# A change to a kernel

A Trainium2 kernel in raw Bass. Each change is traced through the code before it is run; then its result is given, and at the end why.

## The inputs

From the reference program:

~~~python
kernel_name = 'mk_gnn_resnorm_d1_gnn_r8_4d3c3c'
~~~

The reference program's inputs, by name, type and shape:

~~~text
x: float32 [6250, 256]
src: int32 [206250]
dst: int32 [206250]
L0_gnn_W_gc: float32 [256, 256]
L0_gnn_b_gc: float32 [256]
L0_gnn_W_res: float32 [256, 256]
L0_gnn_b_res: float32 [256]
L0_gnn_Wg: float32 [256, 64]
L0_gnn_bg: float32 [64]
L0_gnn_w1: float32 [64, 256, 512]
L0_gnn_b1: float32 [64, 512]
L0_gnn_w2: float32 [64, 512, 256]
L0_gnn_b2: float32 [64, 256]
L0_gnn_gamma: float32 [256]
L0_gnn_beta: float32 [256]
~~~

## The kernel

This version passes the check below. Parts that the changes do not touch are left out, as marked.

~~~python
from contextlib import ExitStack
import concourse.bass as bass
from concourse import mybir
ALU = mybir.AluOpType
ACT = mybir.ActivationFunctionType
AX = mybir.AxisListType
F32 = mybir.dt.float32
F32R = mybir.dt.float32r
BF16 = mybir.dt.bfloat16
I32 = mybir.dt.int32
U32 = mybir.dt.uint32
ds = bass.ds
P = 128
# ... lines 14 to 20 stand in the diff
WB = 8
OHB = 4
NOWHERE = 1 << 20
SC = 8
def gnn_kernel(nc, x, src, dst, W_gc, b_gc, W_res, b_res, Wg, bg, w1, b1, w2, b2, gamma, beta, out):
    N, D = x.shape
    E = src.shape[0]
    NEXP = Wg.shape[1]
    H = w1.shape[2]
    K, HK = D // P, H // P
    NB = -(-N // P)
    NPAD = NB * P
    TAIL = N - (NB - 1) * P
# ... lines 34 to 40 stand in the diff
    NSG = EPAD // (P * SC)
    NWT = -(-(NB * P // WN) // P)
    WPB = P // WN
    BPB = WPB // WB
    WV = WN * NB
    LROWS = CAP + P
    NSLOT = NEXP * LROWS
    TMAX = (2 * N + NEXP * (P - 1)) // P + 1
# ... lines 49 to 51 left out
    BPG = 8
    NFG = (NB - 1) // BPG
# ... lines 54 to 60 stand in the diff
    srcpad = nc.dram_tensor("srcpad", (PADROWS, ROW), I32, kind="Internal").ap()
    dstpad = nc.dram_tensor("dstpad", (PADROWS, ROW), I32, kind="Internal").ap()
# ... lines 63 to 66 left out
    with ExitStack() as ctx:
        def sb(name, shape, dt=F32):
            return ctx.enter_context(nc.sbuf_tensor(name, shape, dt))
        def sem(name):
            return ctx.enter_context(nc.semaphore(name))
        with nc.sbuf_tensor("parts_r", [P, NB * 2 * D], F32R) as parts_r:
            parts = parts_r[:, :].rearrange("p (b d) -> p b d", b=NB)
        big = sb("big", [P, NB * 2 * D])
        G = big[:, :].rearrange("p (b d) -> p b d", b=NB)
# ... lines 76 to 85 left out
        def part(at, words):
            return work[:, at:at + words]
# ... lines 88 to 101 left out
        spare = part(A1 + NROW, NROW // 2).bitcast(BF16)
# ... lines 103 to 105 left out
        dst_w = part(A2, NWT * P).bitcast(I32).rearrange("p (t c) -> p t c", t=NWT)
# ... lines 107 to 109 left out
        hi_w = part(0, NWT * P).bitcast(I32).rearrange("p (t c) -> p t c", t=NWT)
        padlist = part(A2, NSLOT // P * 4).bitcast(I32).rearrange("p (r c) -> p r c", c=4)
# ... lines 112 to 114 left out
        assert A1 + NROW + NROW // 2 <= A2 and A3 + 2 * PADS <= AW and 2 * (HB1 + HB2) <= OHW and NWT * P <= A2
        piece = [part(s * BLK7 * D, BLK7 * D).rearrange("p (b d) -> p b d", b=BLK7) for s in range(2)]
        slow_sums = part(0, NB * D).rearrange("p (b d) -> p b d", b=NB)
        slow_rows = part(AW, SC * D).rearrange("p (c d) -> p c d", c=SC)
        slow_hot = part(AW + SC * D, SC * P).rearrange("p (c n) -> p c n", c=SC)
        assert SC * (D + P) <= OHW and 2 * BLK7 <= NB
        w1s = part(0, RING * K * H).rearrange("p (s k h) -> p s k h", s=RING, k=K)
# ... lines 122 to 129 stand in the diff
        T3 = T2 + 2 * H
        hs = part(T3, 2 * H).rearrange("p (s h) -> p s h", s=2)
        T4 = T3 + 2 * H
        yo = part(T4, RING * D).rearrange("p (s d) -> p s d", s=RING)
        T5 = T4 + RING * D
        b1_s = work[0:NEXP, T5:T5 + H]
        assert T5 + H <= AW + OHW and T5 >= AW and FB + RING * (HK + 1) * D <= NB * 2 * D
        NWIN = NWT * P
# ... lines 138 to 140 left out
        src_lo = edge[:, 0:EW // 2].bitcast(BF16).rearrange("p (g c) -> p g c", g=NHG)
# ... lines 142 to 153 left out
        ident = sb("ident", [P, P])
        onesf = sb("onesf", [P, P])
# ... lines 156 to 160 left out
        below = sb("below", [P, 3, NWT])
        signs = sb("signs", [P, 5, NWT])
        row_w = sb("row_w", [P, NWT], I32)
        edge_w = sb("edge_w", [P, NWT], I32)
        deg_w = sb("deg_w", [P, WN, NWT])
# ... lines 166 to 168 left out
        Wg_s = sb("Wg_s", [P, K, NEXP])
# ... lines 170 to 173 left out
        rs_out = sb("rs_out", [P, NB])
        rs_in = sb("rs_in", [P, 2 * NWT])
# ... lines 176 to 188 stand in the diff
        top8 = sb("top8", [P, 2, 8])
        top8i = sb("top8i", [P, 2, 8], U32)
        expert = sb("expert", [P, 2, 2, 2])
        both = sb("both", [P, 2, 2, NEXP], BF16)
        before = sb("before", [P, 2, NEXP], BF16)
# ... lines 194 to 204 left out
        lt = sb("lt", [P, RING, 4], I32)
# ... lines 206 to 210 left out
        inv = sb("inv", [P, BPG])
        eps_c = sb("eps_c", [P, 1])
# ... lines 213 to 219 stand in the diff
        turned_ps = [bank[6 + m].rearrange("p (t n) -> p t n", t=4) for m in range(2)]
        built_ps = [banks[:, 2 * s:2 * s + 2, :] for s in range(2)]
        agg_ps = [bank[4], bank[5]]
        slow_ps = bank[5]
        xT_ps = bank[6].rearrange("p (b k n) -> p b k n", b=2, k=K)
        logit_ps = bank[7][:, 0:2 * NEXP].rearrange("p (b e) -> p b e", b=2)
        rank_ps = bank[7][:, 2 * NEXP:4 * NEXP].rearrange("p (b e) -> p b e", b=2)
        tx_ps = [bank[i][:, 0:K * P].rearrange("p (k n) -> p k n", k=K) for i in (0, 1)]
        h_ps = [bank[i] for i in (2, 3)]
        hT_ps = [bank[i].rearrange("p (k n) -> p k n", k=HK) for i in (6, 7)]
        y_ps = [bank[i][:, 0:D] for i in (4, 5)]
        sum_ps, sq_ps = bank[6][:, 0:D], bank[7][:, 0:D]
        src_in, feats_in, weights_in, bases_in, pads_out = sem("src_in"), sem("feats_in"), sem("weights_in"), sem("bases_in"), sem("pads_out")
        tails_set, lists_set, lists_out, y_zeroed = sem("tails_set"), sem("lists_set"), sem("lists_out"), sem("y_zeroed")
        iotas, consts, b1_in = sem("iotas"), sem("consts"), sem("b1_in")
# ... lines 235 to 242 stand in the diff
        digits_ready, digits_turned, edges_ready = sem("digits_ready"), sem("digits_turned"), sem("edges_ready")
        deg_ready, deg_placed, general_ready, blocks_ready = sem("deg_ready"), sem("deg_placed"), sem("general_ready"), sem("blocks_ready")
        piece_ready, piece_out = sem("piece_ready"), [sem("piece_out0"), sem("piece_out1")]
        slow_edges_in, slow_rows_in, slow_hot_ready, slow_summed, slow_used = (
            sem("slow_edges_in"), sem("slow_rows_in"), sem("slow_hot_ready"), sem("slow_summed"), sem("slow_used"))
        slow_res_in, slow_added, slow_res_out = sem("slow_res_in"), sem("slow_added"), sem("slow_res_out")
        onehot_ready, built, evacuated, summed, x_made, res_in = (
            sem("onehot_ready"), sem("built"), sem("evacuated"), sem("summed"), sem("x_made"), [sem("res_in0"), sem("res_in1")])
        x_turned, xT_ready = sem("x_turned"), sem("xT_ready")
        logits_done, both_ready, gap_ready, egap_ready = sem("logits_done"), sem("both_ready"), sem("gap_ready"), sem("egap_ready")
        ranks_done, slots_ready = sem("ranks_done"), sem("slots_ready")
        list_out = [sem("list_out0"), sem("list_out1")]
        x_out = [sem("x_out0"), sem("x_out1")]
        x_in = sem("x_in")
        tables, tables_col, tiles_ready, b1_turned, b1_ready = (
# ... lines 258 to 264 stand in the diff
        y_in = [sem("y_in0"), sem("y_in1")]
        y_summed, sum_done = sem("y_summed"), sem("sum_done")
        centred, squared, sq_done, sq_used = sem("centred"), sem("squared"), sem("sq_done"), sem("sq_used")
        root_ready, var_ready, f_in, f_ready, f_used = (
            sem("root_ready"), sem("var_ready"), [sem("f_in0"), sem("f_in1")], sem("f_ready"), sem("f_used"))
        lnvar_ready, lnroot_ready, out_ready, out_done = sem("lnvar_ready"), sem("lnroot_ready"), sem("out_ready"), sem("out_done")
# ... lines 271 to 275 left out
        def blocks(a, b0, n):
            return a[b0 * P:(b0 + n) * P, :].rearrange("(b p) d -> p b d", p=P)
        def blocks_of(j):
            return 1 if isinstance(j, int) and j == NPAIR else 2
        def rows_of(j):
            return TAIL if isinstance(j, int) and j == NPAIR else P
# ... lines 282 to 288 stand in the diff
            sp.dma_start(bases_i[:, 0:NROW - 1], dst[0:(NROW - 1) * ROW].rearrange("(r c) -> r c", c=ROW)[:, 0:1].rearrange("r c -> c r"),
                         allow_slow_non_contiguous=True).then_inc(bases_in, 16)
            sp.dma_start(bases_i[:, NROW - 1:NROW], dst[(NROW - 1) * ROW:(NROW - 1) * ROW + 1].rearrange("(p c) -> p c", p=1)).then_inc(bases_in, 16)
            sp.wait_ge(tails_set, 1)
            sp.dma_start(src_i[0:EREST, EC:EC + 1], src[EC * P:E].rearrange("(p c) -> p c", c=1)).then_inc(src_in, 16)
            sp.dma_start(G[:, 0:NB - 1, D:2 * D], blocks(x, 0, NB - 1)).then_inc(feats_in, 16)
            sp.dma_start(G[0:TAIL, NB - 1, D:2 * D], x[(NB - 1) * P:N, :]).then_inc(feats_in, 16)
            for m, (a, flat) in enumerate(((dst, dst_flat), (src, src_flat))):
# ... lines 297 to 301 left out
            sp.wait_ge(consts, 1)
            n = N * 2 // P
            sp.dma_start(ytab[0:n * P, :].rearrange("(p r) d -> p r d", p=P),
# ... lines 305 to 313 stand in the diff
                for j in range(NPC):
                    sp.wait_ge(piece_ready, j + 1)
                    sp.dma_start(blocks(htab, j * BLK7, BLK7), piece[j % 2]).then_inc(piece_out[j % 2], 16)
                with sp.Fori(0, NSG) as g:
                    sp.wait_ge(slow_used, g + 1)
                    sp.dma_start(slow_src[:, :], src_flat[ds(g * (P * SC), P * SC)].rearrange("(p c) -> p c", p=P)).then_inc(slow_edges_in, 16)
                    sp.dma_start(slow_dst[:, :], dst_flat[ds(g * (P * SC), P * SC)].rearrange("(p c) -> p c", p=P)).then_inc(slow_edges_in, 16)
                with sp.Fori(0, NB) as b:
                    sp.dma_start(fblk, restab[ds(b * P, P), :]).then_inc(slow_res_in, 16)
                    sp.wait_ge(slow_added, b + 1)
                    sp.dma_start(restab[ds(b * P, P), :], fblk).then_inc(slow_res_out, 16)
# ... lines 325 to 327 left out
            def load_res(j, s, nb):
                sp.dma_start(res_buf[s][:, 0:nb, :], restab[ds(j * (2 * P), nb * P), :].rearrange("(b p) d -> p b d", p=P)).then_inc(res_in[s], 16)
# ... lines 330 to 336 stand in the diff
                for s in range(2):
                    store_x(i * 2 + s, s, 2)
# ... lines 339 to 345 left out
            sp.dma_start(F[:, :, :], blocks(xtab, 0, NB)).then_inc(x_in, 16)
# ... lines 347 to 349 left out
            last = sp.value_load(last_i[0:1, 0:1], min_val=1, max_val=TMAX)
            with sp.Fori(0, TLOOP // RING) as i:
                for s in range(RING):
                    t = i * RING + s
                    with sp.If(t < last + 1):
# ... lines 355 to 358 left out
                        sent, used, at = sp.to_reg(i * 16 + 16), sp.to_reg(t + 1), sp.snap(e * LROWS + j * P)
# ... lines 360 to 362 left out
                        sp.dma_start(lt[:, s, :], lists[ds(at, P), :]).then_inc(list_in[s], 16)
                        with sp.If(j == 0):
                            sp.dma_start(w1s[:, ds(ws, 1), :, :].rearrange("p s k h -> p (s k) h"),
                                         w1[ds(e, 1), :, :].rearrange("e (k p) h -> p (e k) h", p=P)).then_inc(w_in[s], 16)
                            sp.dma_start(w2s[:, ds(ws, 1), :, :].rearrange("p s k d -> p (s k) d"),
                                         w2[ds(e, 1), :, :].rearrange("e (k p) d -> p (e k) d", p=P)).then_inc(w_in[s], 16)
                            sp.dma_start(b2s[:, ds(ws, 1), :].rearrange("p s d -> p (s d)"),
                                         b2[ds(e, 1), :].to_broadcast([P, D])).then_inc(w_in[s], 16)
                        with sp.Else():
                            sp.sem_inc(w_in[s], 48)
# ... lines 373 to 378 left out
            with sp.Fori(0, NFG // 2) as i:
                for s in range(2):
                    sp.wait_ge(y_summed, i * 2 + (s + 1))
                    sp.dma_start(ybuf[:, s].rearrange("p b k d -> p b (k d)"),
                                 yv[ds(i * 2 + s, 1)].rearrange("g p b e -> p (g b) e")).then_inc(y_in[s], 16)
# ... lines 384 to 403 left out
        def _(pool):
# ... lines 405 to 412 left out
            for t in range(NWT):
                pool.indirect_dma_start(found[:, t, :], None, dstpad, bass.IndirectOffsetOnAxis(ap=row_w[:, t:t + 1], axis=0)).then_inc(found_in, 16)
            pool.wait_ge(edge_ready, 1)
            for ends, flat, done in ((dst_w, dst_flat, dst_w_in), (src_w, src_flat, src_w_in)):
                for t in range(NWT):
                    pool.indirect_dma_start(ends[:, t, :], None, flat.rearrange("(n o) -> n o", o=1),
                                            bass.IndirectOffsetOnAxis(ap=edge_w[:, t:t + 1], axis=0)).then_inc(done, 16)
            pool.wait_ge(general_ready, 1)
            is_general = pool.value_load(general[0:1, 0:1], min_val=0, max_val=1)
            with pool.If(is_general > 0):
                for s in range(2):
                    pool.wait_ge(piece_out[s], 16 * sum(j % 2 == s for j in range(NPC)))
# ... lines 425 to 443 left out
            with pool.Fori(0, NPAIR // 2) as i:
# ... lines 445 to 450 left out
            last = pool.value_load(last_i[0:1, 0:1], min_val=1, max_val=TMAX)
            def fetch(t, i, s):
                with pool.If(t < last + 1):
                    listed, turned = pool.to_reg(i * 16 + 16), pool.to_reg(t + 1)
# ... lines 455 to 463 stand in the diff
                    t = i * RING + s
                    with pool.If(t < last):
                        done = pool.to_reg(t + 3)
                        pool.wait_ge(tiles_ready, 1)
                        pool.wait_ge(y_ready, done)
# ... lines 469 to 475 stand in the diff
                q = P if g < NFG else TAIL
                pool.tensor_tensor(v, v, gb_s[0:q, 1, :].unsqueeze(1).to_broadcast([q, n, D]), ALU.add).then_inc(f_ready, 1)
        @block.scalar
        def _(act):
            for m, w in enumerate((W_gc, W_res)):
                act.dma_start(Wx_s[:, :, m, :], w.rearrange("(k p) n -> p k n", p=P)).then_inc(weights_in, 16)
            act.dma_start(Wg_s[:, :, :], Wg.rearrange("(k p) n -> p k n", p=P)).then_inc(weights_in, 16)
            for tile, v in ((bias_x[:, 0, :], b_gc), (bias_x[:, 1, :], b_res), (bg_s[:, :], bg),
                            (gb_s[:, 0, :], gamma), (gb_s[:, 1, :], beta)):
                act.dma_start(tile, v.unsqueeze(0).to_broadcast([P, v.shape[0]])).then_inc(weights_in, 16)
# ... lines 486 to 538 stand in the diff
            is_general = act.value_load(general[0:1, 0:1], min_val=0, max_val=1)
            with act.If(is_general > 0):
                act.wait_ge(deg_clipped, 3)
                nc.scalar.activation(rs_in[:, 0:NB], degs[:, 1, :], ACT.Sqrt).then_inc(deg_root, 1)
            def evacuate(n, h, i):
# ... lines 544 to 546 left out
                act.wait_ge(built, n * BPB + (i + OHB + 1))
                nc.scalar.copy(counts[h][:, :, i * WB * WN:(i + 1) * WB * WN].rearrange("p b (h w) -> p h w b", h=2),
                               built_ps[i % 2][:, :, 0:WB * WV // 2].rearrange("p h (w b) -> p h w b", b=NB)).then_inc(evacuated, 1)
            def turn_x(j, nb):
                act.wait_ge(x_turned, j + 1)
                nc.scalar.copy(xTp[:, 0:nb], xT_ps[:, 0:nb]).then_inc(xT_ready, 1)
# ... lines 553 to 579 left out
            nc.scalar.copy(b1T[:, :, :], bank[7][:, 0:HK * NEXP].rearrange("p (k e) -> p k e", k=HK)).then_inc(b1_ready, 1)
            act.wait_ge(tiles_ready, 1)
            act.drain()
            last = act.value_load(last_i[0:1, 0:1], min_val=1, max_val=TMAX)
# ... lines 584 to 590 stand in the diff
                e = act.snap((code >> CE) & (NEXP - 1))
                act.wait_ge(tile_done, t + (RING - 1))
                act.wait_ge(b1_ready, 1)
                act.wait_ge(hT_done, t + 3)
                for k in range(HK):
                    nc.scalar.activation(h1[:, s % 2, k, :], hT_ps[s % 2][:, k, :], ACT.Gelu,
                                         bias=b1T[:, k, ds(e, 1)]).then_inc(h1_ready, 1)
            turned(0, 0)
            turned(1, 1)
            with act.Fori(0, TLOOP // RING) as i:
# ... lines 601 to 615 left out
            nc.scalar.activation(scale[:, :], mean[:, :], ACT.Sqrt, bias=eps_c[:, :]).then_inc(root_ready, 1)
# ... lines 617 to 619 left out
                nc.scalar.activation(inv[0:q, 0:n], moments[0:q, 0:n, 1], ACT.Sqrt, bias=eps_c[0:q, :]).then_inc(lnroot_ready, 1)
        @block.tensor
# ... lines 622 to 631 stand in the diff
            pe.wait_ge(bases_float, 1)
            for m in range(2):
                last = pe.matmul(bases_ps[:, m, :], onesf[0:1, :], bases_f[:, m * (NROW // 2):(m + 1) * (NROW // 2)], start=True, stop=True)
            last.then_inc(bases_ready, 1)
            def count(g, s):
                pe.wait_ge(hist_ready, g + 1)
                for c in range(HC):
# ... lines 639 to 672 stand in the diff
                    if t > 0:
                        pe.wait_ge(edges_ready, 2 * (t // 4 - 1) + m + 1)
                    for q in range(min(4, NWT - t)):
                        last = pe.transpose(turned_ps[m][:, q, :], v[:, t + q, :], ident[:, :])
                    last.then_inc(digits_turned, 1)
            pe.wait_ge(deg_ready, 1)
            for h in range(2):
                for s in range(WN):
                    pe.matmul(small[:, h * 32:h * 32 + NWT], pick[:, h * WN + s, :], deg_w[:, s, :], start=(s == 0), stop=(s == WN - 1))
            pe.matmul(small[0:1, 64:65], held[:, :], onesf[:, 0:1], start=True, stop=True).then_inc(deg_placed, 1)
            pe.wait_ge(general_ready, 1)
            is_general = pe.value_load(general[0:1, 0:1], min_val=0, max_val=1)
            with pe.If(is_general > 0):
                with pe.Fori(0, NSG) as g:
# ... lines 687 to 689 left out
                    with pe.Fori(0, NB) as b:
# ... lines 691 to 694 left out
                        for c in range(SC):
                            last = pe.matmul(slow_ps[:, D:D + 1], slow_hot[:, c, :], onesf[:, 0:1], start=(c == 0), stop=(c == SC - 1))
                        last.then_inc(slow_summed, 1)
            def build(n, i):
                pe.wait_ge(general_ready, 1)
                pe.wait_ge(onehot_ready, n * BPB + (i + 1))
                pe.wait_ge(evacuated, n * BPB + (i + 1))
                for w in range(WB):
                    at = (w % 4) * WV
                    last = pe.matmul(built_ps[i % 2][:, w // 4, at:at + WV], oh_lo[i % OHB][:, :, w], oh_v[i % OHB][:, :, w], start=True, stop=True)
                last.then_inc(built, 1)
            def add_up(n, h, q):
                if q == 0:
                    pe.wait_ge(general_ready, 1)
                    pe.wait_ge(evacuated, n * BPB + (BPB + 2))
                    pe.wait_ge(x_made, n + 1)
                for b in quarter(q):
                    if isinstance(n, int) and n == 0 and (b == quarter(q)[0] or b % BLK7 == 0):
                        pe.wait_ge(split, b // BLK7 + 1)
                    last = pe.matmul(agg_ps[h], counts[h][:, b, :], parts[:, b, :], start=(b == 0), stop=(b == NB - 1))
                if q == 3:
                    last.then_inc(summed, 1)
# ... lines 717 to 775 left out
            for k in range(HK):
                m = pe.transpose(bank[7][:, k * NEXP:(k + 1) * NEXP], b1_s[:, k * P:(k + 1) * P], ident[0:NEXP, 0:NEXP])
            m.then_inc(b1_turned, 1)
            pe.wait_ge(tables_col, 2)
            pe.matmul(bank[2][0:NEXP, 0:1], tri_eq[0:NEXP, 0:NEXP], cntc[:, 1:2], start=True, stop=True).then_inc(tables, 1)
            pe.wait_ge(tables_col, 3)
            pe.matmul(bank[2][0:1, 0:TMAX], onesf[0:NEXP, 0:1], ended[:, 0:TMAX], start=True, stop=True)
            pe.matmul(bank[3][0:1, 0:TMAX], cntc[:, 1:2], ended[:, 0:TMAX], start=True, stop=True)
            pe.matmul(bank[5][0:1, 0:TMAX], cntc[:, 3:4], ended[:, 0:TMAX], start=True, stop=True)
            pe.matmul(bank[6][0:1, 0:1], cntc[:, 1:2], onesf[0:NEXP, 0:1], start=True, stop=True).then_inc(tables, 1)
            pe.wait_ge(tiles_ready, 1)
            pe.wait_ge(b1_ready, 1)
# ... lines 788 to 797 stand in the diff
                return pe.snap(code & (RING - 1)), pe.snap((code >> CE) & (RING - 1))
            def layer1(t, i, s, ws):
# ... lines 800 to 803 left out
                for k in range(K):
                    m = pe.matmul(h_ps[s % 2][:, :], xT[:, s % 2, k, :], w1s[:, ds(ws, 1), k, :].rearrange("p s h -> p (s h)"),
                                  start=(k == 0), stop=(k == K - 1))
# ... lines 807 to 862 left out
        def _(dve):
# ... lines 864 to 866 left out
            dve.memset(G[:, NB - 1, D:2 * D], 0.0).then_inc(tails_set, 1)
# ... lines 868 to 879 left out
            for m in range(3):
                dve.tensor_scalar(below[:, m, :], first_w[:, :], m - 0.5, None, ALU.add)
            dve.tensor_scalar(iota[:, P:192], iota[:, 0:192 - P], float(P), None, ALU.add)
            dve.tensor_scalar(ident[:, :], iota[:, 0:P], pcol[:, :], None, ALU.is_equal)
# ... lines 884 to 891 stand in the diff
            dve.sem_inc(tx_ready, 2)
            dve.sem_inc(h1_ready, 2 * HK)
            dve.sem_inc(hs_ready, 2)
            dve.sem_inc(y_summed, 2)
# ... lines 896 to 901 left out
            src_g = src_i.rearrange("p (g c) -> p g c", g=NHG)
            digit_g = digit_i.rearrange("p (g c) -> p g c", g=NHG)
# ... lines 904 to 911 left out
            def count(g, s):
                dve.wait_ge(hist_used, g + 1)
# ... lines 914 to 947 stand in the diff
            dve.tensor_scalar(tri_b[:, :], iota[:, 0:P], pcol[:, :], None, ALU.is_gt)
            dve.tensor_scalar(tri_eq[:, :], iota[:, 0:P], pcol[:, :], None, ALU.is_ge)
            for m in range(4):
                dve.tensor_scalar(pcols[:, m:m + 1], pcol[:, :], float(WN), float(m % WN - (m // WN) * P), ALU.mult, ALU.add)
# ... lines 952 to 961 stand in the diff
            dve.tensor_tensor(rel_w, dst_w, first_w[:, :].unsqueeze(2).to_broadcast([P, NWT, P]), ALU.subtract)
            dve.drain()
# ... lines 964 to 972 stand in the diff
            dve.drain().then_inc(deg_ready, 1)
            dve.wait_ge(deg_placed, 1)
            dve.tensor_scalar(rs_in[:, :].rearrange("p (t h) -> p h t", h=2), small[:, 0:64].rearrange("p (h t) -> p h t", h=2)[:, :, 0:NWT],
                              1.0, None, ALU.max).then_inc(deg_clipped, 1)
            dve.tensor_scalar(general_f[:, :], small[0:1, 64:65], 2.0 * E, None, ALU.is_lt)
# ... lines 978 to 992 stand in the diff
            dve.drain()
            is_general = dve.value_load(general[0:1, 0:1], min_val=0, max_val=1)
            with dve.If(is_general > 0):
                for j in range(NPC):
                    if j >= 2:
                        dve.wait_ge(piece_out[j % 2], 16 * (j // 2))
                    b = slice(j * BLK7, (j + 1) * BLK7)
                    dve.tensor_tensor(piece[j % 2], parts[:, b, 0:D].bitcast(F32), parts[:, b, D:2 * D].bitcast(F32), ALU.add
                                      ).then_inc(piece_ready, 1)
                for s in range(2):
                    dve.wait_ge(piece_out[s], 16 * sum(j % 2 == s for j in range(NPC)))
# ... lines 1004 to 1021 left out
                dve.wait_ge(deg_root, 3)
                dve.reciprocal(rs_in[:, 0:NB], rs_in[:, 0:NB])
                dve.drain()
                with dve.Fori(0, NB) as b:
                    dve.wait_ge(slow_res_in, b * 16 + 16)
                    dve.scalar_tensor_tensor(fblk, slow_sums[:, ds(b, 1), :].rearrange("p b d -> p (b d)"), rs_in[:, ds(b, 1)], fblk,
                                             ALU.mult, ALU.add).then_inc(slow_added, 1)
                dve.memset(edge_v, -1.0)
                dve.drain()
            def one_hots(n, i):
                first = n * WPB + i * WB
                dve.wait_ge(built, n * BPB + (i + 1))
# ... lines 1034 to 1036 left out
            def make_x(n, j, s, h, half):
# ... lines 1038 to 1041 left out
                at, rs = pair_x[s][:, h, :], rs_in[:, ds(n, 1)]
                dve.scalar_tensor_tensor(at, agg_ps[h][:, 0:D], rs, res_buf[s][:, h, :], ALU.mult, ALU.add)
                dve.drain()
                dve.scalar_tensor_tensor(at, agg_ps[h][:, D:2 * D], rs, at, ALU.mult, ALU.add).then_inc(x_made, 1)
            def choose(j, s, nb, valid):
# ... lines 1047 to 1054 left out
                dve.tensor_tensor(gap[:, s, 0:nb], top8[:, 0:nb, 1], top8[:, 0:nb, 0], ALU.subtract).then_inc(gap_ready, 1)
# ... lines 1056 to 1100 left out
            def step(j, s, half):
                after, first = j - 1, isinstance(j, int) and j == 0
# ... lines 1103 to 1180 left out
            last = dve.value_load(last_i[0:1, 0:1], min_val=1, max_val=TMAX)
# ... lines 1182 to 1185 left out
            def result(t, i, s):
# ... lines 1187 to 1192 left out
                dve.tensor_scalar(yo[:, s, :], yo[:, s, :], lt[:, s, 2:3].bitcast(F32), None, ALU.mult).then_inc(y_ready, 1)
# ... lines 1194 to 1204 left out
            for g in range(NFG + 1):
# ... lines 1206 to 1210 left out
                dve.tensor_tensor(Fg, Fg, ybuf[0:q, g % 2, 0:n, 1], ALU.add).then_inc(y_summed, 1)
# ... lines 1212 to 1214 left out
            for g in range(NFG + 1):
                q, n = (P, BPG) if g < NFG else (TAIL, 1)
                Fg = F[0:q, g * BPG:g * BPG + n, :]
                dve.tensor_tensor(Fg, Fg, mean[0:q, :].unsqueeze(1).to_broadcast([q, n, D]), ALU.subtract).then_inc(centred, 1)
            dve.wait_ge(sq_done, 1)
            dve.tensor_scalar(mean[:, :], sq_ps, 1.0 / N, None, ALU.mult).then_inc(var_ready, 1)
# ... lines 1221 to 1225 left out
            for g in range(NFG + 1):
# ... lines 1227 to 1231 left out
                dve.tensor_tensor(Fg, Fg, fbuf[0:q, g % 2, 0:n], ALU.add).then_inc(f_used, 1)
# ... lines 1233 to 1265 left out
~~~

## The check

Each version is built for the chip and then run in the instruction-level simulator with its race detector on. The run must end, and the outputs must be finite and agree with the reference within bounds. A version can fail by a data race, a semaphore race, a deadlock, NaN or inf, wrong values, a read of memory that it has not written, or a refusal by the build. The simulator fills memory that was never written with NaN and refuses most reads of bytes that still belong to an earlier tile. The race detector takes semaphore waits and drains, with what follows from them, as order. Queue order serves between TensorE's matmuls and transposes, except in the row-tile case below; on another engine it does not order a compute instruction's write after an earlier compute instruction's read, whatever the distance. It also counts as data races, when nothing orders them, two engines on one PSUM bank and 32-partition quadrant, reads included; two matmuls from different row tiles of one tiling mode into one bank and quadrant; and two Pool instructions in which different Q7 cores both read or both write the same 16 partitions, the cores being counted from each operand's start partition. A wait on an engine's compute instruction covers its earlier compute instructions. Most reads of SBUF or PSUM bytes last written under another tensor's name are refused, padding included.

## Change 1, to the kernel above

~~~diff
--- before.py
+++ after.py
@@ -14,7 +14,7 @@
 CAP = 1024
 EPS = 1e-5
 RING = 8
-XS = 4
+AHEAD = 6
 HC = 16
 ROW = 256
 WN = 2
@@ -34,7 +34,6 @@
     EC = E // P
     EREST = E - EC * P
     NHG = -(-(EC + 1) // HC)
-    LEAD = 7
     NROW = -(-E // ROW)
     PADROWS = -(-(NROW * ROW + P) // (P * SC)) * (P * SC) // ROW
     EPAD = PADROWS * ROW
@@ -54,7 +53,7 @@
     BLK7 = 7
     NPC = NB // BLK7
     assert NB % BLK7 == 0 and (NB - 1) % (2 * BPG) == 0 and NPAIR * 2 + 1 == NB and NPAIR % 2 == 0
-    assert NHG % 2 == 1 and NROW % 2 == 0 and BPB == 2 * OHB and NB - NWT == 24 and WV * 4 <= 512
+    assert NHG % 2 == 1 and NROW % 2 == 0 and BPB == 2 * OHB and NB % 2 == 1 and NHG // 2 >= NB and WV * 4 <= 512
     restab = nc.dram_tensor("restab", (NPAD, D), F32, kind="Internal").ap()
     xtab = nc.dram_tensor("xtab", (NPAD, D), F32, kind="Internal").ap()
     htab = nc.dram_tensor("htab", (NPAD, D), F32, kind="Internal").ap()
@@ -122,8 +121,8 @@
         w2s = big[:, FB:FB + RING * HK * D].rearrange("p (s k d) -> p s k d", s=RING, k=HK)
         b2s = big[:, FB + RING * HK * D:FB + RING * (HK + 1) * D].rearrange("p (s d) -> p s d", s=RING)
         T0 = RING * K * H
-        xg = part(T0, XS * D).rearrange("p (s d) -> p s d", s=XS)
-        T1 = T0 + XS * D
+        xg = part(T0, RING * D).rearrange("p (s d) -> p s d", s=RING)
+        T1 = T0 + RING * D
         xT = part(T1, 2 * D).rearrange("p (s k n) -> p s k n", s=2, k=K)
         T2 = T1 + 2 * D
         h1 = part(T2, 2 * H).rearrange("p (s k n) -> p s k n", s=2, k=HK)
@@ -176,13 +175,13 @@
         pair_mem = sb("pair_mem", [P, 4 * D])
         pair_x = [pair_mem[:, s * 2 * D:(s + 1) * 2 * D].rearrange("p (b d) -> p b d", b=2) for s in range(2)]
         fblk = pair_mem[:, 0:D]
-        fT = pair_mem[:, D:2 * D].rearrange("p (k n) -> p k n", k=K)
         bias_x = pair_mem[:, 2 * D:4 * D].rearrange("p (m d) -> p m d", m=2)
         mean, scale = pair_mem[:, 0:D], pair_mem[:, D:2 * D]
         res_mem = sb("res_mem", [P, 4 * D])
         res_buf = [res_mem[:, s * 2 * D:(s + 1) * 2 * D].rearrange("p (b d) -> p b d", b=2) for s in range(2)]
         Wx_s = res_mem[:, :].rearrange("p (k m d) -> p k m d", k=K, m=2)
         xTp = sb("xTp", [P, 2, K, P])
+        fT = [xTp[:, s] for s in range(2)]
         picks = sb("picks", [P, 2, 2, 2, NEXP])
         ranked = sb("ranked", [P, 2, 2, NEXP])
         logit = sb("logit", [P, 2, NEXP])
@@ -213,7 +212,7 @@
         banks = ctx.enter_context(nc.psum_tensor("banks", [P, 8, 512], F32))
         bank = [banks[:, i, :] for i in range(8)]
         hist_ps = bank[0][:, 0:NB]
-        gc_ps, res_ps = bank[1][:, 0:D], bank[2][:, 0:D]
+        prod_ps = [bank[1], bank[2]]
         fT_ps = bank[3][:, 0:K * P].rearrange("p (k n) -> p k n", k=K)
         bases_ps = banks[:, 4:6, 0:NROW // 2]
         small = bank[4]
@@ -235,8 +234,9 @@
         hist_ready, hist_used, hist_done = sem("hist_ready"), sem("hist_used"), sem("hist_done")
         deg_clipped, deg_root, rs_ready = sem("deg_clipped"), sem("deg_root"), sem("rs_ready")
         f_staged, fT_summed, fT_ready = sem("f_staged"), sem("fT_summed"), sem("fT_ready")
-        multiplied, gc_copied, res_added, res_out = sem("multiplied"), sem("gc_copied"), sem("res_added"), sem("res_out")
-        scaled, split = sem("scaled"), sem("split")
+        bias_ready, multiplied, prod_copied = sem("bias_ready"), sem("multiplied"), sem("prod_copied")
+        res_out = [sem(f"res_out{j}") for j in range(NPC)]
+        upper_ready, split = sem("upper_ready"), sem("split")
         bases_float, bases_ready, rows_counted, row_ready = sem("bases_float"), sem("bases_ready"), sem("rows_counted"), sem("row_ready")
         found_in, found_counted, edge_ready = sem("found_in"), sem("found_counted"), sem("edge_ready")
         dst_w_in, src_w_in, window_counted = sem("dst_w_in"), sem("src_w_in"), sem("window_counted")
@@ -258,7 +258,7 @@
             sem("tables"), sem("tables_col"), sem("tiles_ready"), sem("b1_turned"), sem("b1_ready"))
         list_in = [sem(f"list_in{s}") for s in range(RING)]
         y_out = [sem(f"y_out{s}") for s in range(RING)]
-        xg_in = [sem(f"xg_in{s}") for s in range(XS)]
+        xg_in = [sem(f"xg_in{s}") for s in range(RING)]
         w_in = [sem(f"w_in{s}") for s in range(RING)]
         tx_done, tx_ready, h_done, hs_ready, hT_done, h1_ready, tile_done, y_ready = (
             sem("tx_done"), sem("tx_ready"), sem("h_done"), sem("hs_ready"), sem("hT_done"), sem("h1_ready"), sem("tile_done"), sem("y_ready"))
@@ -282,7 +282,8 @@
         def quarter(q):
             return range(q * NB // 4, (q + 1) * NB // 4)
         NW = 16 * 8
-        B_FOUND, B_WINDOW = 8, NB - NWT
+        B_ROWS, B_FOUND, B_WINDOW = (0, 8), (18, 6), (34, -(-NWT // 2))
+        G_ROW, G_EDGE = 13, 29
         @block.sync
         def _(sp):
             sp.dma_start(src_i[:, 0:EC], src[0:EC * P].rearrange("(p c) -> p c", p=P)).then_inc(src_in, 16)
@@ -305,9 +306,10 @@
                          zeros[:, :].unsqueeze(1).to_broadcast([P, n, D])).then_inc(y_zeroed, 16)
             sp.dma_start(ytab[n * P:2 * N, :], zeros[0:2 * N - n * P, :]).then_inc(y_zeroed, 16)
             for j in range(NPC):
-                sp.wait_ge(res_added, (j + 1) * BLK7 + 1)
-                sp.dma_start(blocks(restab, j * BLK7, BLK7), G[:, j * BLK7:(j + 1) * BLK7, D:2 * D]).then_inc(res_out, 16)
-            sp.wait_ge(res_out, 16 * NPC)
+                sp.wait_ge(prod_copied, (j + 1) * BLK7 + 2)
+                sp.dma_start(blocks(restab, j * BLK7, BLK7), G[:, j * BLK7:(j + 1) * BLK7, D:2 * D]).then_inc(res_out[j], 16)
+            for j in range(NPC):
+                sp.wait_ge(res_out[j], 16)
             sp.wait_ge(general_ready, 1)
             is_general = sp.value_load(general[0:1, 0:1], min_val=0, max_val=1)
             with sp.If(is_general > 0):
@@ -330,7 +332,7 @@
             def store_x(j, s, nb):
                 sp.wait_ge(x_made, j * 2 + (nb + 2))
                 sp.dma_start(xtab[ds(j * (2 * P), nb * P), :].rearrange("(b p) d -> p b d", p=P), pair_x[s][:, 0:nb, :]).then_inc(x_out[s], 16)
-            sp.wait_ge(gc_copied, NB + 1)
+            sp.wait_ge(prod_copied, NB + 2)
             for s in range(2):
                 load_res(s, s, 2)
             with sp.Fori(0, NPAIR // 2 - 1) as i:
@@ -455,9 +457,9 @@
                     pool.wait_ge(tiles_ready, 1)
                     pool.wait_ge(list_in[s % RING], listed)
                     pool.wait_ge(tx_done, turned)
-                    pool.indirect_dma_start(xg[:, s % XS, :], None, xtab, bass.IndirectOffsetOnAxis(ap=lt[:, s % RING, 0:1], axis=0)
-                                            ).then_inc(xg_in[s % XS], 16)
-            for t in range(XS):
+                    pool.indirect_dma_start(xg[:, s % RING, :], None, xtab, bass.IndirectOffsetOnAxis(ap=lt[:, s % RING, 0:1], axis=0)
+                                            ).then_inc(xg_in[s % RING], 16)
+            for t in range(AHEAD):
                 fetch(t, 0, t)
             with pool.Fori(0, TLOOP // RING) as i:
                 for s in range(RING):
@@ -469,7 +471,7 @@
                         pool.indirect_dma_start(ytab, bass.IndirectOffsetOnAxis(ap=lt[:, s, 1:2], axis=0), yo[:, s, :], None,
                                                 bounds_check=2 * N - 1, oob_is_err=False
                                                 ).then_inc(y_out[s], 16)
-                    fetch(t + XS, i + (s + XS) // RING, s + XS)
+                    fetch(t + AHEAD, i + (s + AHEAD) // RING, s + AHEAD)
             for g in range(NFG + 1):
                 pool.wait_ge(f_in[g % 2], 16 * (g // 2 + 1))
                 v, n = (fbuf[:, g % 2], BPG) if g < NFG else (fbuf[0:TAIL, g % 2, 0:1], 1)
@@ -486,53 +488,88 @@
             def count_below(signs_out, ends, threshold, total):
                 nc.scalar.activation(signs_out, ends, ACT.Sign, bias=threshold, scale=-1.0, accum_out=total)
             nc.scalar.preload_act_table(ACT.Sign)
+            def stage_feats(b):
+                if not isinstance(b, int) or b > 0:
+                    act.wait_ge(fT_summed, b)
+                nc.scalar.copy(fblk, G[:, ds(b, 1), D:2 * D].rearrange("p b d -> p (b d)")).then_inc(f_staged, 1)
+            def turn_feats(b, s):
+                act.wait_ge(fT_summed, b + 1)
+                nc.scalar.copy(fT[s], fT_ps).then_inc(fT_ready, 1)
+            def copy_product(b, s):
+                act.wait_ge(multiplied, b + 1)
+                nc.scalar.copy(G[:, ds(b, 1), :].rearrange("p b d -> p (b d)"), prod_ps[s]).then_inc(prod_copied, 1)
+            def feats_step(b, s):
+                if not isinstance(b, int) or b > 0:
+                    copy_product(b - 1, 1 - s)
+                if not isinstance(b, int) or b + 1 < NB:
+                    turn_feats(b + 1, 1 - s)
+                if not isinstance(b, int) or b + 2 < NB:
+                    stage_feats(b + 2)
+            def share(b, first, n):
+                return range((b - first) * NWT // n, (b - first + 1) * NWT // n)
+            act.wait_ge(feats_in, 32)
+            stage_feats(0)
+            turn_feats(0, 0)
+            stage_feats(1)
             act.wait_ge(bases_ready, 1)
-            act.wait_ge(consts, 1)
-            for t in range(NWT):
-                at = (spare[:, 0:NROW].rearrange("p (h r) -> p h r", h=2), banks[:, 1:3, 0:NROW // 2], banks[:, 6:8, 0:NROW // 2])[t % 3]
-                count_below(at, bases_ps, below[:, 0, t:t + 1], signs[:, 0, t:t + 1])
-                if t % 3 == 2:
-                    act.drain()
+            first, n = B_ROWS
+            for b in range(first, first + n):
+                feats_step(b, b % 2)
+                for t in share(b, first, n):
+                    at = (spare[:, 0:NROW].rearrange("p (h r) -> p h r", h=2), banks[:, 6:8, 0:NROW // 2])[t % 2]
+                    count_below(at, bases_ps, below[:, 0, t:t + 1], signs[:, 0, t:t + 1])
+                    if t % 2 == 1:
+                        act.drain()
             act.drain().then_inc(rows_counted, 1)
-            def feats_block(b):
-                act.wait_ge(fT_summed, b + 1)
-                nc.scalar.copy(fblk, G[:, ds(b, 1), D:2 * D].rearrange("p b d -> p (b d)")).then_inc(f_staged, 1)
-                act.wait_ge(fT_summed, b + 2)
-                nc.scalar.copy(fT[:, :, :], fT_ps).then_inc(fT_ready, 1)
-                act.wait_ge(multiplied, b + 1)
-                nc.scalar.copy(G[:, ds(b, 1), 0:D].rearrange("p b d -> p (b d)"), gc_ps).then_inc(gc_copied, 1)
-            act.wait_ge(feats_in, 32)
-            with act.Fori(0, B_FOUND) as b:
-                feats_block(b)
+            with act.Fori((first + n) // 2, B_FOUND[0] // 2) as i:
+                for s in range(2):
+                    feats_step(i * 2 + s, s)
             act.wait_ge(found_in, 16 * NWT)
-            for b in range(B_FOUND, B_FOUND + 5):
-                feats_block(b)
-                for t in range((b - B_FOUND) * NWT // 5, (b - B_FOUND + 1) * NWT // 5):
+            first, n = B_FOUND
+            for b in range(first, first + n):
+                feats_step(b, b % 2)
+                for t in share(b, first, n):
                     count_below(found[:, t, :], found[:, t, :], below[:, 0, t:t + 1], signs[:, 1, t:t + 1])
             act.drain().then_inc(found_counted, 1)
-            with act.Fori(B_FOUND + 5, B_WINDOW) as b:
-                feats_block(b)
+            with act.Fori((first + n) // 2, B_WINDOW[0] // 2) as i:
+                for s in range(2):
+                    feats_step(i * 2 + s, s)
             act.wait_ge(dst_w_in, 16 * NWT)
-            with act.Fori(B_WINDOW, NB) as b:
-                feats_block(b)
-                tile = dst_w[:, ds(b - B_WINDOW, 1), :].rearrange("p t c -> p (t c)")
+            def count_window(t):
+                tile = dst_w[:, ds(t, 1), :].rearrange("p t c -> p (t c)")
                 act.drain()
                 for m in range(3):
-                    count_below(spare[:, m * P:(m + 1) * P], tile, below[:, m, ds(b - B_WINDOW, 1)], signs[:, 2 + m, ds(b - B_WINDOW, 1)])
+                    count_below(spare[:, m * P:(m + 1) * P], tile, below[:, m, ds(t, 1)], signs[:, 2 + m, ds(t, 1)])
+            first, n = B_WINDOW
+            with act.Fori(first // 2, (first + n) // 2) as i:
+                for s in range(2):
+                    feats_step(i * 2 + s, s)
+                    for q in range(2):
+                        count_window(i * 4 + (2 * s + q - 2 * first))
+            for b in range((first + n) // 2 * 2, NB):
+                feats_step(b, b % 2)
+                for t in range(2 * (b - first), min(2 * (b - first) + 2, NWT)):
+                    count_window(t)
+            copy_product(NB - 1, (NB - 1) % 2)
             act.drain().then_inc(window_counted, 1)
             act.wait_ge(deg_clipped, 1)
             nc.scalar.activation(rs_out[:, :], degs[:, 0, :], ACT.Sqrt).then_inc(deg_root, 1)
+            def upper_part(j):
+                act.wait_ge(res_out[j], 16)
+                for b in range(j * BLK7, (j + 1) * BLK7):
+                    m = nc.scalar.activation(parts[:, b, D:2 * D], G[:, b, 0:D], ACT.Copy, scale=rs_out[:, b:b + 1])
+                m.then_inc(upper_ready, 1)
+            act.wait_ge(rs_ready, 1)
+            act.drain()
+            for j in range(3):
+                upper_part(j)
             for t in range(0, NWT, 4):
                 n = min(4, NWT - t)
                 for m, v in enumerate((edge_lo, edge_v)):
                     act.wait_ge(digits_turned, 2 * (t // 4) + m + 1)
                     nc.scalar.copy(v[:, t * P:(t + n) * P].rearrange("p (t n) -> p t n", t=n), turned_ps[m][:, 0:n, :]).then_inc(edges_ready, 1)
-            act.wait_ge(rs_ready, 1)
-            with act.Fori(0, NPC) as i:
-                for q in range(BLK7):
-                    v = G[:, ds(i * BLK7 + q, 1), 0:D].rearrange("p b d -> p (b d)")
-                    m = nc.scalar.activation(v, v, ACT.Copy, scale=rs_out[:, ds(i * BLK7 + q, 1)])
-                m.then_inc(scaled, 1)
+            for j in range(3, NPC):
+                upper_part(j)
             act.wait_ge(deg_clipped, 2)
             nc.scalar.activation(rs_in[:, :], rs_in[:, :], ACT.Sqrt).then_inc(deg_root, 1)
             act.wait_ge(general_ready, 1)
@@ -584,7 +621,7 @@
             nc.scalar.preload_act_table(ACT.Gelu)
             def turned(t, s):
                 act.wait_ge(h_done, t + 1)
-                act.wait_ge(tx_done, t + (XS + 1))
+                act.wait_ge(tx_done, t + (RING + 1))
                 nc.scalar.copy(xT[:, s % 2], tx_ps[s % 2]).then_inc(tx_ready, 1)
             def gelu(t, s):
                 code = act.value_load(tile_i[0:1, 0, ds(t, 1)], min_val=0, max_val=(8 * NEXP * RING) - 1)
@@ -622,10 +659,9 @@
         def _(pe):
             pe.wait_ge(consts, 1)
             pe.sem_inc(hist_used, 2)
-            pe.sem_inc(fT_summed, 1)
             pe.sem_inc(built, OHB)
             pe.sem_inc(summed, 2)
-            pe.sem_inc(tx_done, XS)
+            pe.sem_inc(tx_done, RING)
             pe.sem_inc(tile_done, RING)
             pe.sem_inc(h_done, 2)
             pe.sem_inc(hT_done, 2)
@@ -639,34 +675,39 @@
                     last = pe.matmul(hist_ps, hist_lo[s][:, :, c], hist_hi[s][:, :, c], start=False, stop=False, skip_group_check=True)
                 last.then_inc(hist_used, 1)
             def turn_feats(b):
+                if not isinstance(b, int) or b > 0:
+                    pe.wait_ge(weights_in, NW)
+                    pe.wait_ge(fT_ready, b)
                 pe.wait_ge(weights_in, NW)
                 pe.wait_ge(f_staged, b + 1)
                 for k in range(K):
                     m = pe.transpose(fT_ps[:, k, :], fblk[:, k * P:(k + 1) * P], ident[:, :])
                 m.then_inc(fT_summed, 1)
-            def multiply(b):
-                pe.wait_ge(weights_in, NW)
+            def multiply(b, s):
+                pe.wait_ge(bias_ready, 1)
                 pe.wait_ge(fT_ready, b + 1)
-                pe.wait_ge(gc_copied, b + 1)
-                pe.wait_ge(res_added, b + 1)
-                for m, ps in enumerate((gc_ps, res_ps)):
+                pe.wait_ge(prod_copied, b + 1)
+                for m in range(2):
                     for k in range(K):
-                        last = pe.matmul(ps, fT[:, k, :], Wx_s[:, k, m, :], start=(k == 0), stop=(k == K - 1))
+                        last = pe.matmul(prod_ps[s][:, m * D:(m + 1) * D], fT[s][:, k, :], Wx_s[:, k, m, :], start=(k == 0), stop=(m == 0 and k == K - 1))
+                last = pe.matmul(prod_ps[s][:, D:2 * D], onesf[0:1, :], bias_x[0:1, 0, :], start=False, stop=True)
                 last.then_inc(multiplied, 1)
+            def feats_step(b, s):
+                if not isinstance(b, int) or b + 1 < NB:
+                    turn_feats(b + 1)
+                count(b * 2, 0)
+                multiply(b, s)
+                count(b * 2 + 1, 1)
             pe.matmul(hist_ps, zeros[:, 0:P], zeros[:, 0:NB], start=True, stop=False, skip_group_check=True)
-            with pe.Fori(0, LEAD) as i:
+            pe.wait_ge(weights_in, NW)
+            turn_feats(0)
+            with pe.Fori(0, (NB - 1) // 2) as i:
                 for s in range(2):
-                    count(i * 2 + s, s)
-            with pe.Fori(0, NHG // 2 - LEAD) as i:
-                turn_feats(i)
-                count(i * 2 + 2 * LEAD, 0)
-                multiply(i)
-                count(i * 2 + (2 * LEAD + 1), 1)
-            count(NHG - 1, 0)
+                    feats_step(i * 2 + s, s)
+            feats_step(NB - 1, 0)
+            for g in range(2 * NB, NHG):
+                count(g, g % 2)
             pe.matmul(hist_ps, zeros[:, 0:P], zeros[:, 0:NB], start=False, stop=True, skip_group_check=True).then_inc(hist_done, 1)
-            with pe.Fori(NHG // 2 - LEAD, NB) as b:
-                turn_feats(b)
-                multiply(b)
             pe.wait_ge(digits_ready, 1)
             for t in range(0, NWT, 4):
                 for m, v in enumerate((low_w, rel_w)):
@@ -788,10 +829,10 @@
             last = pe.value_load(last_i[0:1, 0:1], min_val=1, max_val=TMAX)
             def turn(t, i, s):
                 pe.wait_ge(tiles_ready, 1)
-                pe.wait_ge(xg_in[s % XS], i * (16 * RING // XS) + (16 * (s % RING // XS) + 16))
+                pe.wait_ge(xg_in[s % RING], i * 16 + 16)
                 pe.wait_ge(tx_ready, t + 1)
                 for k in range(K):
-                    m = pe.transpose(tx_ps[s % 2][:, k, :], xg[:, s % XS, k * P:(k + 1) * P], ident[:, :])
+                    m = pe.transpose(tx_ps[s % 2][:, k, :], xg[:, s % RING, k * P:(k + 1) * P], ident[:, :])
                 m.then_inc(tx_done, 1)
             def slots_of(t):
                 code = pe.value_load(tile_i[0:1, 1, ds(t, 1)], min_val=0, max_val=RING * RING - 1)
@@ -884,8 +925,7 @@
             dve.wait_ge(bases_in, 32)
             dve.tensor_copy(bases_f[:, :], bases_i[:, :]).then_inc(bases_float, 1)
             dve.drain().then_inc(consts, 1)
-            dve.sem_inc(gc_copied, 1)
-            dve.sem_inc(res_added, 1)
+            dve.sem_inc(prod_copied, 2)
             dve.sem_inc(evacuated, 2)
             dve.sem_inc(x_made, 2)
             dve.sem_inc(y_ready, 2)
@@ -914,34 +954,27 @@
                 dve.tensor_tensor(hist_lo[s], src_lo[:, ds(g, 1), :].to_broadcast([P, P, HC]), iota_lo16[:, :, :], ALU.is_equal)
                 dve.tensor_tensor(hist_hi[s], src_hi[:, ds(g, 1), :].to_broadcast([P, NB, HC]), iota_hi16[:, :, :], ALU.is_equal
                                   ).then_inc(hist_ready, 1)
-            def residual(b):
-                dve.wait_ge(multiplied, b + 1)
-                dve.tensor_tensor(G[:, ds(b, 1), D:2 * D].rearrange("p b d -> p (b d)"), res_ps, bias_x[:, 0, :], ALU.add).then_inc(res_added, 1)
-            def count_beside(i):
-                count(i * 2 + 2 * LEAD, 0)
-                residual(i - 1)
-                count(i * 2 + (2 * LEAD + 1), 1)
-            with dve.Fori(0, LEAD) as i:
-                for s in range(2):
-                    count(i * 2 + s, s)
+            def count_pairs(first, end):
+                with dve.Fori(first, end) as i:
+                    for s in range(2):
+                        count(i * 2 + s, s)
+            count_pairs(0, 1)
             dve.wait_ge(weights_in, NW)
             dve.tensor_tensor(bias_x[:, 0, :], bias_x[:, 0, :], bias_x[:, 1, :], ALU.add)
-            for s in range(2):
-                count(2 * LEAD + s, s)
+            dve.drain().then_inc(bias_ready, 1)
+            count_pairs(1, G_ROW)
             dve.wait_ge(rows_counted, 1)
             dve.tensor_scalar(signs[:, 0, :], signs[:, 0, :], 0.5, NROW / 2 - 1.0, ALU.mult, ALU.add)
             dve.drain()
             dve.tensor_scalar(row_w[:, :], signs[:, 0, :], 0.0, None, ALU.max)
             dve.drain().then_inc(row_ready, 1)
-            with dve.Fori(1, B_FOUND + 7) as i:
-                count_beside(i)
+            count_pairs(G_ROW, G_EDGE)
             dve.wait_ge(found_counted, 1)
             dve.tensor_scalar(signs[:, 0, :], row_w[:, :], float(ROW), ROW / 2.0, ALU.mult, ALU.add)
             dve.drain()
             dve.scalar_tensor_tensor(edge_w[:, :], signs[:, 1, :], 0.5, signs[:, 0, :], ALU.mult, ALU.add)
             dve.drain().then_inc(edge_ready, 1)
-            with dve.Fori(B_FOUND + 7, NHG // 2 - LEAD) as i:
-                count_beside(i)
+            count_pairs(G_EDGE, NHG // 2)
             count(NHG - 1, 0)
             dve.tensor_copy(iota_lo[:, :, :], iota[:, 0:P].unsqueeze(2).to_broadcast([P, P, WB]))
             dve.tensor_copy(iota_v[:, :, :], iota[:, 0:WV].unsqueeze(2).to_broadcast([P, WV, WB]))
@@ -952,10 +985,11 @@
             dve.drain()
             for m in range(4):
                 dve.tensor_scalar(pick[:, m, :], iota[:, 0:P], pcols[:, m:m + 1], 0.5, ALU.is_equal, ALU.mult)
-            with dve.Fori(NHG // 2 - LEAD - 1, NB) as b:
-                residual(b)
             dve.wait_ge(hist_done, 1)
             dve.tensor_scalar(degs[:, 0, :], hist_ps, 1.0, None, ALU.max).then_inc(deg_clipped, 1)
+            dve.wait_ge(deg_root, 1)
+            dve.reciprocal(rs_out[:, :], rs_out[:, :])
+            dve.drain().then_inc(rs_ready, 1)
             dve.wait_ge(window_counted, 1)
             dve.wait_ge(src_w_in, 16 * NWT)
             dve.tensor_scalar(hi_w, src_w, P.bit_length() - 1, None, ALU.logical_shift_right)
@@ -964,9 +998,6 @@
             dve.scalar_tensor_tensor(low_w, hi_w, float(-P), src_w, ALU.mult, ALU.add)
             dve.scalar_tensor_tensor(rel_w, rel_w, float(NB), hi_w, ALU.mult, ALU.add)
             dve.drain().then_inc(digits_ready, 1)
-            dve.wait_ge(deg_root, 1)
-            dve.reciprocal(rs_out[:, :], rs_out[:, :])
-            dve.drain().then_inc(rs_ready, 1)
             dve.tensor_tensor(deg_w[:, :, :], signs[:, 3:5, :], signs[:, 2:4, :], ALU.subtract)
             dve.drain()
             dve.tensor_reduce(held[:, :], deg_w[:, :, :], AX.XY, ALU.add)
@@ -978,15 +1009,14 @@
             dve.drain()
             dve.tensor_copy(general[:, :], general_f[:, :])
             dve.drain().then_inc(general_ready, 1)
-            def split_piece(j):
-                dve.wait_ge(scaled, j + 1)
-                b = slice(j * BLK7, (j + 1) * BLK7)
-                dve.tensor_copy(parts[:, b, D:2 * D], G[:, b, 0:D])
-                dve.drain()
-                dve.tensor_tensor(parts[:, b, 0:D], G[:, b, 0:D], parts[:, b, D:2 * D].bitcast(F32), ALU.subtract).then_inc(split, 1)
-            dve.wait_ge(res_out, 16 * NPC)
+            def lower_part(j):
+                dve.wait_ge(upper_ready, j + 1)
+                for b in range(j * BLK7, (j + 1) * BLK7):
+                    m = dve.scalar_tensor_tensor(parts[:, b, 0:D], G[:, b, 0:D], rs_out[:, b:b + 1], parts[:, b, D:2 * D].bitcast(F32),
+                                                 ALU.mult, ALU.subtract)
+                m.then_inc(split, 1)
             for j in range(NPC):
-                split_piece(j)
+                lower_part(j)
             dve.wait_ge(deg_root, 2)
             dve.reciprocal(rs_in[:, :], rs_in[:, :])
             dve.wait_ge(edges_ready, 2 * -(-NWT // 4))
~~~

### Trace

1. Hunks in order.
- `XS` gives way to `AHEAD = 6`; `LEAD` goes; the shape assert changes.
- `xg` grows to RING slots, so `T1`..`T5` move up by 4*D words.
- `fT` moves from `pair_mem` to two slots of `xTp`.
- `gc_ps`, `res_ps` become `prod_ps` (banks 1 and 2, double-buffered, both products in one bank).
- Semaphores: `gc_copied`, `res_added`, `scaled` go; `bias_ready`, `prod_copied`, `res_out[j]`, `upper_ready` come; `xg_in` has 8.
- SP waits on `prod_copied` and `res_out[j]`.
- Pool fetches six tiles ahead.
- ScalarE gets a pipelined `feats_step`, interleaved counts and `upper_part`.
- PE gets pipelined turns, a bias matmul and new counting.
- VectorE loses `residual`, gets `count_pairs`, `lower_part` and an earlier `rs_ready`.

2. Shapes. `NB % 7 == 0`, `(NB - 1) % 16 == 0` and the old `NB - NWT == 24` with NWT = ceil(NB/2) give NB = 49, NWT = 25, NPC = 7. `prod_ps[s]` is copied whole into `G[:, ds(b, 1), :]`, so 2D = 512 and D = 256, K = 2. One product pair fills one 2 KiB bank.

3. Do two groups in one bank lose data? m = 0 runs start, then stop at k = 1. m = 1 starts at k = 0 and clears the bank's bits. The Trainium skill's PSUM page says a `first_mm` clears bits, not data; group 0 has nothing left to add. The bias matmul has `start=False` and covers columns D:2D, whose bits m = 1 has set, so it adds. Operands `onesf[0:1, :]` and `bias_x[0:1, 0, :]` both have one partition at 0. Result: x·W_res + b_gc + b_res on the upper half only, as `residual` gave. All of it is TensorE in order; the K = 1 and K = 128 matmuls are not two row tiles of one mode.

4. Who writes `bias_x` first? DMAs under `weights_in`, then VectorE adds in place after `dve.wait_ge(weights_in, NW)`, and `dve.drain().then_inc(bias_ready, 1)`. `multiply` waits `bias_ready`. Closed.

5. Start of the feature pipeline. ScalarE: `stage_feats(0)` gives f_staged 1. PE `turn_feats(0)` gives fT_summed 1. ScalarE `turn_feats(0, 0)` gives fT_ready 1, then `stage_feats(1)` (fT_summed 1) gives f_staged 2. PE step 0: turn 1 (fT_ready 1, f_staged 2), count 0, multiply 0 (prod_copied 1, preset 2), count 1. ScalarE step 0: turn 1, stage 2 (fT_summed 2). Step 1: copy product 0 (multiplied 1), turn 2 into `fT[0]`, stage 3. The removed `pe.sem_inc(fT_summed, 1)` matches the lowered waits.

6. Slot reuse in the middle, b = 20. Turning 21 into `fT[1]` follows `copy_product(19)`, which waited multiplied 20, so multiply 19 has finished reading that slot. Multiply 20 into bank 1 waits prod_copied 21, meaning 19 copies, blocks 0..18; block 18 was the bank's last user. Turn 21 into bank 3 waits fT_ready 21, meaning block 20 has been copied out. Overwriting `G[.., D:2D]` after ScalarE's own staging read is ordered through f_staged, PE and multiplied, not by the queue.

7. End. PE's loop covers b = 0..47 and `feats_step(48, 0)` turns nothing. ScalarE covers 0..7, 8..17, 18..23, 24..33, `Fori(17, 23)` = 34..45, then 46..48 and `copy_product(48, 0)`. Windows: i = 17 gives t = 0..3, i = 22 gives 20..23, b = 46 gives t = 24, later ranges are empty. All 25 are counted.

8. Counting outputs. t alternates between `spare` and banks 6:8, with a drain after each odd t, so no target is rewritten undrained. `act.wait_ge(consts, 1)` is gone: does `below` stay ordered? PE waited `consts` before the matmuls that signal `bases_ready`, so it follows.

9. Can VectorE and ScalarE block each other? VectorE stops at g = 26 for `rows_counted`; ScalarE's last step for that is b = 7, needing PE's turn 8 in step 7, after count 13. Enough. At g = 58 it waits `found_counted`; b = 23 needs turn 24, after count 45. Enough. `found_in` needs `row_ready`, already given; `dst_w_in` needs `edge_ready`, likewise. PE finishes with counts 98..NHG-1, and VectorE produces them all.

10. Scaling. `parts_r` is closed before `big` is taken, which suggests the two share bytes. `upper_part(j)` writes `parts[:, b, D:2*D]`, possibly over the residual still being stored. `act.wait_ge(res_out[j], 16)` orders that store first; each piece has its own semaphore. `G[:, b, 0:D]` was written by ScalarE itself and `act.drain()` follows, after `rs_ready`. `lower_part` waits `upper_ready` j+1, computes G*rs - upper and writes the same elements it reads. No stale name is read: `G`'s lower half is still `big`'s, the upper half is read as `parts`.

11. Order of the new waits. VectorE: `hist_done`, deg_clipped 1, then `deg_root` 1. ScalarE reaches that Sqrt after `window_counted`, which needs nothing later from VectorE. ScalarE's three upper parts need SP stores that need only `prod_copied`. Then edges need `digits_turned`, given by PE after `digits_ready`; VectorE reaches that before any `upper_ready` wait. No cycle.

12. Reuse of `res_mem` and `xTp`. `load_res` overwrites `Wx_s` after `prod_copied` NB + 2 = 51, so all multiplies are done. `turn_x` writes `xTp` later still.

13. Tiles. Fetch t waits tx_done t+1 with preset 8, so slot t % 8 was turned at t-8. The lead of 6 stays below the 8 `lt` slots: fetch t+6 needs the list slot of t-2, whose scatter has been issued. `turn` waits i*16 + 16, one gather per slot per round; the old formula already used the tile's own round in i. `turned` waits t + RING + 1, matching the preset.

14. Space. With H = 512, T5 = 8192 + 2048 + 512 + 1024 + 1024 + 2048 = 14848, end 15360. Non-overlap of `slow_sums` with `slow_rows` asks AW ≥ 12544, and OHW ≥ 3072, giving at least 15616. The assert holds on that reading; AW's definition and the time of the `b1_s` load are left out.

15. Weighing. No printed line gives a fault. The riskiest access is `upper_part` writing over the residual half of `G`, closed by `act.wait_ge(res_out[j], 16)`. What remains is the unseen layout around the moved `T1`..`T5` and unseen uses of the altered semaphores. The forecast is a pass.

Verdict before the run: it passes the check (chance of passing: 79 in 100).

### Result

The version passed the check.

## Why change 1 passed

A near version deadlocked:

~~~text
DeadlockException: Deadlock detected!
simulate(): machine quiescent with 10 timeline(s) still parked — deadlock:
  Core 0: PE waits for DVE, DVE waits for PE.
  The program has branches, so an instruction said to be still to come may never run.
  Core 0: PE is stuck at I-3864 (EventSemaphore, just before kernel.py:692): bias_ready (Sem121) is 0 and must be >= 1. DVE I-7586 (Drain, just after kernel.py:963) would add 1, but comes 7 instructions after I-10610, where DVE is stuck.
[cut]
~~~

From that version to this one:

~~~diff
--- before.py
+++ after.py
@@ -959,9 +959,9 @@
                     for s in range(2):
                         count(i * 2 + s, s)
-            count_pairs(0, 2)
+            count_pairs(0, 1)
             dve.wait_ge(weights_in, NW)
             dve.tensor_tensor(bias_x[:, 0, :], bias_x[:, 0, :], bias_x[:, 1, :], ALU.add)
             dve.drain().then_inc(bias_ready, 1)
-            count_pairs(2, G_ROW)
+            count_pairs(1, G_ROW)
             dve.wait_ge(rows_counted, 1)
             dve.tensor_scalar(signs[:, 0, :], signs[:, 0, :], 0.5, NROW / 2 - 1.0, ALU.mult, ALU.add)
~~~

The place most easily broken is the position of `dve.drain().then_inc(bias_ready, 1)` in VectorE's program. By the code, `count(g, s)` on VectorE waits `hist_used` ≥ g + 1. PE presets `hist_used` to 2 and adds 1 per `count`. PE's first `feats_step` runs `count(0)`, then `multiply(0, 0)`, which waits `bias_ready`, and only then `count(1)`.

So before `bias_ready`, PE can raise `hist_used` to 3 at most. VectorE can then pass g = 0, 1 and 2; g = 3 needs 4. `count_pairs(0, 1)` asks only for g = 0 and 1, both covered by the preset, so VectorE reaches the bias addition and the drain. PE then goes on.

The near version had `count_pairs(0, 2)`, hence g = 2 and 3 before the drain. Its message puts PE at `bias_ready (Sem121) is 0 and must be >= 1`, with the DVE Drain that would add 1 coming 7 instructions after I-10610, where DVE is stuck. I-10610 is likely the g = 3 wait on `hist_used`; that part of the message is cut. The rule, from the code: VectorE may not need a `count` that PE issues behind the wait VectorE has yet to satisfy.

On a chip. No chip run of this version is shown, and a pass in the simulator leaves that open.

The trace in hindsight. The forecast was right, but the deciding place was not traced. Step 4 established who adds to `bias_ready`, not whether VectorE can reach that line. Step 5 listed "count 0, multiply 0" without the `bias_ready` wait. Step 9 tested VectorE against ScalarE, at g = 26 and g = 58, and never VectorE against PE at g = 0 to 3.

One false step: step 11, "need only `prod_copied`". SP's earlier queue also waits `tails_set` and `consts`, harmlessly.

Steps 9 (the `row_ready` wait), 13 (list slots) and 14 (`AW`) rested on left-out lines, and step 10's sharing of bytes on inference. The pass settles step 15's doubts about layout and altered semaphores for the simulator, on the paths run with these inputs.

To carry over. When a producer's setup is placed among iterations of a ring handshake, count how many iterations it can run before its signal: the preset plus what the consumer releases before waiting for that signal.
